# A change to a kernel

A Trainium2 kernel in raw Bass. Each change is traced through the code before it is run; then its result is given, and at the end why.

## The inputs

The reference program's inputs, by name, type and shape:

~~~text
x: float32 [16, 256, 256]
ctx_2048: float32 [16, 256, 512]
mask_BxS2_if0: int32 [16, 256]
mask_BxS2_fk1: float32 [16, 256]
g_xattn: float32 [2]
g_ffn: float32 [2]
L0_xattn_W_in: float32 [256, 256]
L0_xattn_b_in: float32 [256]
L0_xattn_g_res: float32 [256]
L0_xattn_g_init: float32 [512]
L0_ffn_cn_w1: float32 [256, 256]
L0_ffn_cn_b1: float32 [256]
L0_ffn_cn_w2: float32 [256, 128]
L0_ffn_cn_b2: float32 [128]
L0_ffn_cn_w3: float32 [128, 64]
L0_ffn_cn_b3: float32 [64]
L0_ffn_cn_w4: float32 [64, 1]
L0_ffn_cn_b4: float32 [1]
L0_ffn_gc_w1: float32 [256, 128]
L0_ffn_gc_b1: float32 [128]
L0_ffn_gc_w2: float32 [128, 64]
L0_ffn_gc_b2: float32 [64]
L0_ffn_gc_w3: float32 [64, 1]
L0_ffn_gc_b3: float32 [1]
L0_ffn_adaptive_range: float32 [1]
L1_xattn_W_src: float32 [512, 512]
L1_xattn_b_src: float32 [512]
L1_xattn_W_tgt: float32 [256, 256]
L1_xattn_b_tgt: float32 [256]
L1_xattn_W_out: float32 [256, 512]
L1_xattn_b_out: float32 [256]
L1_ffn_U1: float32 [256, 64]
L1_ffn_V1: float32 [64, 1024]
L1_ffn_b1: float32 [1024]
L1_ffn_U2: float32 [1024, 64]
L1_ffn_V2: float32 [64, 256]
L1_ffn_b2: float32 [256]
~~~

## The kernel

This version passes the check below. Parts that the changes do not touch are left out, as marked.

~~~python
import math
from contextlib import ExitStack
import numpy as np
import concourse.bass as bass
from concourse import mybir
F32 = mybir.dt.float32
F32R = mybir.dt.float32r
I32 = mybir.dt.int32
# ... lines 9 to 14 stand in the diff
TS = S // P
DK = D // P
FK = DC // P
GROUP = 512
GT = GROUP // P
NG = B * S // GROUP
HEADS, HD = 8, 32
QH = 4
# ... lines 23 to 25 left out
LANES = 4
ROUND = LANES * CYCLES
ITEMS = NG * CYCLES
LN_EPS = 1e-5
RMS_EPS = 1e-5
LOGP = -0.001
DT = -math.log(-math.expm1(LOGP))
SCALE = 1.0 / math.sqrt(HD)
# ... lines 34 to 41 stand in the diff
    r, m = divmod(slot, ROUND + 1)
    return r * ROUND + m if slot >= 0 and m < ROUND and r < NG // LANES else None
def group_of(m):
# ... lines 45 to 47 left out
def globals_at(slot):
    return [(n, slot - first_slot(n) - 1) for n in range(NG) if 0 <= slot - first_slot(n) - 1 < 3]
def global_slots_before(slot):
    return sum(1 for t in range(slot) if globals_at(t))
SLOTS = first_slot(NG - 1) + ROUND + 1
def need(eng, sem, count):
    if isinstance(count, int) and count <= 0:
        return
    eng.wait_ge(sem, count)
def need_alone(eng, sem, count, passed):
    if isinstance(count, int):
        return need(eng, sem, count)
    eng.wait_ge(sem, count)
    eng.sem_inc(passed, 1)
def over_pairs(eng, n, body):
    body(0, 0)
    body(1, 1)
    with eng.Fori(1, n // 2 - 1) as i:
        body(2 * i, 0)
        body(2 * i + 1, 1)
    body(n - 2, 0)
    body(n - 1, 1)
def beyond(b, n):
    return isinstance(b, int) and b >= n
def is_last(b, n):
    return isinstance(b, int) and b == n - 1
def is_first(b):
    return isinstance(b, int) and b == 0
def build(nc, x, ctx_in, lens, mask, g_xattn, g_ffn, w_in, b_in, g_res, g_init,
# ... lines 77 to 81 left out
    out_dram = out.rearrange("(n c) (k p) d -> n p c k d", c=GROUP // S, p=P)
    with ExitStack() as whole:
        def sb(name, shape, dt=F32, stack=whole):
# ... lines 85 to 91 stand in the diff
        ident = sb("ident", [P, P])
        ones_bf = sb("ones_bf", [P, P], BF16)
        q1_col = sb("q1_col", [P, TS])
# ... lines 95 to 99 left out
        mask_b = sb("mask_b", [P, B, S])
        mask_col = sb("mask_col", [P, B, TS])
# ... lines 102 to 109 left out
        wsrcT = sb("wsrcT", [P, FK, 2 * D])
        wtgtT = sb("wtgtT", [P, DK, D])
# ... lines 112 to 117 stand in the diff
        u2_sb = sb("u2_sb", [P, F // P, RANK])
        v2_sb = sb("v2_sb", [P, D])
# ... lines 120 to 130 left out
        with ExitStack() as st:
# ... lines 132 to 155 left out
            wtgt_raw = sb("wtgt_raw", [P, DK, D], F32, st)
            wout_raw = sb("wout_raw", [P, DK, 2 * D], F32, st)
        with ExitStack() as st:
# ... lines 159 to 184 left out
            b_g1 = sb("b_g1", [P, 2 * LANES], F32, st)
            b_g2 = sb("b_g2", [D // 4, 2 * LANES], F32, st)
# ... lines 187 to 200 stand in the diff
            c_xnTq = sb("c_xnTq", [P, DK, S], F32, st)
            c_kT = sb("c_kT", [P, DK, S], F32, st)
# ... lines 203 to 209 stand in the diff
        with ExitStack() as st:
            sb("c_last", [P, 18 * KB + KB // 2], F32, st)
# ... lines 212 to 218 left out
        s_lens, s_wa, s_wb, s_wc, s_wd = (sem(n) for n in ("lens_in", "weights_a_in", "weights_b_in",
                                                           "weights_c_in", "weights_d_in"))
        s_zero, s_const, s_vconst = sem("ident_zeroed"), sem("pool_consts"), sem("dve_consts")
        s_bchain, s_boundT_ps, s_boundT = sem("bound_chain"), sem("boundT_in_psum"), sem("boundT_copied")
        s_hit, s_cnt, s_end, s_patch = (sem("hits_ready"), sem("hit_counts_in_psum"), sem("ends_ready"),
                                        sem("patches_ready"))
        s_winT_ps, s_winT = sem("w_inT_in_psum"), sem("w_inT_ready")
        s_wT_ps, s_wT = sem("weightT_in_psum"), sem("weightT_copied")
        s_gate, s_scaled = sem("gates_ready"), sem("weights_scaled")
        s_passed = sem("waits_passed")
        s_x0_in, s_x_in = sem("first_x_in"), sem("rest_of_x_in")
        a_ctx_in = [sem(f"a_ctx_in{s}") for s in range(2)]
        a_bn, a_stat, a_ssqd, a_pre, a_scale = (sem("a_" + n) for n in (
            "bn_stats", "moments_ready", "square_sums_ready", "scale_chain", "scales_ready"))
        a_xs_ok, a_xsT_ps, a_xsT_ok, a_u_ok = (sem("a_" + n) for n in (
            "xs_ready", "xsT_in_psum", "xsT_copied", "u_ready"))
        a_z_ok, a_e_ok, a_mT_ok, a_out_ps, a_xb, a_x1 = (sem("a_" + n) for n in (
            "lag_ready", "decay_ready", "mix_ready", "out_in_psum", "bias_added", "x_updated"))
        a_nbn, a_nstat, a_npre, a_next = (sem("a_" + n) for n in (
            "next_bn", "next_moments", "next_chain", "next_stats_ready"))
        b_xn_ok, b_xT_ps, b_o_ok = sem("b_xn_ready"), sem("b_xnT_in_psum"), sem("b_state_ready")
        b_ps = [sem(f"b_layer{i}_in_psum") for i in range(1, 5)]
        b_ok = [sem(f"b_layer{i}_ready") for i in range(1, 5)]
        b_gps, b_gok, b_kbok = sem("b_global_in_psum"), sem("b_global_ready"), sem("b_offset_ready")
        b_mid, b_upd = sem("b_update_chain"), sem("b_cycle_done")
        b_back, b_x2 = sem("b_result_in_psum"), sem("b_x_updated")
        b_nbn, b_nstat, b_npre, b_next = (sem("b_" + n) for n in (
            "next_bn", "next_moments", "next_chain", "next_stats_ready"))
        c_ctx_in = [sem(f"c_ctx_in{s}") for s in range(2)]
        c_xn_ok, c_ctxT_ps, c_ctxT_ok, c_xnT_ps, c_xnTq_ok, c_xnT_ok = (sem("c_" + n) for n in (
            "xn_ready", "ctxT_in_psum", "ctxT_copied", "xnT_in_psum", "xnTq_copied", "xnT_copied"))
        c_k_ps, c_k_ok, c_q_ps, c_q_ok, c_v_ps, c_vraw, c_v_ok = (sem("c_" + n) for n in (
# ... lines 251 to 259 stand in the diff
        c_nbn, c_nstat, c_npre, c_next = (sem("c_" + n) for n in (
            "next_bn", "next_moments", "next_chain", "next_stats_ready"))
        s_v1, d_phi = sem("v1_parts_ready"), sem("d_lowrank_high_ready")
        d_xn_ok, d_xT_ps, d_xT_ok, d_p_ps, d_p_ok, d_h_ps, d_h_ok = (sem("d_" + n) for n in (
            "xn_ready", "xnT_in_psum", "xnT_copied", "lowrank_in_psum", "lowrank_copied",
            "hidden_in_psum", "hidden_ready"))
        d_q_ps, d_q_ok, d_y_ps, d_y_ok, d_xb, d_stored = (sem("d_" + n) for n in (
# ... lines 267 to 279 left out
        loads_c = [
            (wsrc_raw[:], w_src.rearrange("(c p) f -> p c f", p=P)),
            (wtgt_raw[:], w_tgt.rearrange("(c p) f -> p c f", p=P)),
# ... lines 283 to 289 stand in the diff
            (cw2[:], cn_w2.rearrange("(c p) e -> p c e", p=P)), (cw3[:], cn_w3),
            (cw4_col[:], cn_w4), (cb1[:], column(cn_b1)), (cb2[:], column(cn_b2)),
# ... lines 292 to 305 left out
        weight_turns = ([(wsrc_raw, o, f, wsrcT) for f in range(FK) for o in range(FK)]
                        + [(wtgt_raw, o, f, wtgtT) for f in range(DK) for o in range(DK)]
# ... lines 308 to 313 stand in the diff
            need(eng, c_pT_dve, n)
        block = whole.enter_context(nc.Block())
        @block.sync
        def _(sp):
            sp.dma_start(lens_i[:], lens).then_inc(s_lens, 16)
            for dst, src in loads_a:
                sp.dma_start(dst, src, allow_slow_non_contiguous=True).then_inc(s_wa, 16)
            sp.dma_start(a_ctx[0][:], ctx_dram[0]).then_inc(a_ctx_in[0], 16)
            sp.dma_start(a_ctx[1][:], ctx_dram[1]).then_inc(a_ctx_in[1], 16)
            def load_x(q):
                return sp.dma_start(
# ... lines 325 to 329 left out
            def stream_a(b, s):
                need(sp, a_u_ok, b - 1)
                need(sp, a_ssqd, b - 1)
                sp.dma_start(a_ctx[s][:], ctx_dram[b]).then_inc(a_ctx_in[s], 16)
            sp.wait_ge(s_winT_ps, 1)
            sp.wait_ge(s_patch, B)
            parts = ([(s_wb, loads_b[i:i + 3]) for i in range(0, len(loads_b), 3)]
                     + [(s_wc, loads_c[0:1]), (s_wc, loads_c[1:3]), (s_wc, loads_c[3:6]), (s_wc, loads_c[6:])])
            for b in range(2, B):
                stream_a(b, b % 2)
                done, part = parts[b - 4] if 4 <= b < 4 + len(parts) else (s_wb, ())
                for dst, src in part:
                    sp.dma_start(dst, src, allow_slow_non_contiguous=True).then_inc(done, 16)
            for dst, src in loads_d:
                sp.dma_start(dst, src, allow_slow_non_contiguous=True).then_inc(s_wd, 16)
            sp.wait_ge(b_o_ok, 1)
            def stream_c(b, s):
                need(sp, c_ctxT_ps, 2 * (b - 1))
                sp.dma_start(c_ctx[s][:], ctx_dram[b]).then_inc(c_ctx_in[s], 16)
            def stack_c(b, s):
                if isinstance(b, int) and b == 1:
# ... lines 351 to 370 stand in the diff
                             .rearrange("p (c k) d -> p c k d", k=TS)).then_inc(d_stored, 16)
            over_pairs(sp, NG, store)
            sp.wait_ge(d_stored, 16 * NG)
        @block.gpsimd
        def _(pool):
# ... lines 376 to 388 left out
            def next_stats(b, s, tiles, mv, tmp, nstat, npre, nnext, count):
                need_alone(pool, nstat, count, s_passed)
                nc.gpsimd.tensor_scalar(tmp[:], mv[:, :, 1], LN_EPS, None, ALU.add).then_inc(npre, 1)
                nc.gpsimd.tensor_copy(mu[:, bass.ds(tiles * b, tiles)], mv[:, :, 0]).then_inc(nnext, 1)
# ... lines 393 to 395 left out
            def scales_a(b, s):
# ... lines 397 to 399 left out
                nc.gpsimd.tensor_scalar(a_tmp[s][:, 0:TS], a_mv[s][:, :, 1], 1.0 + RMS_EPS,
                                        RMS_EPS * LN_EPS, ALU.mult, ALU.add).then_inc(a_pre, 1)
                need_alone(pool, a_ssqd, b + 1, s_passed)
                nc.gpsimd.tensor_scalar(a_tmp[s][:, TS:2 * TS], a_ssq[s][:], 1.0 / DC, RMS_EPS,
                                        ALU.mult, ALU.add).then_inc(a_pre, 1)
                need(pool, a_pre, 2 * b + 2)
                nc.gpsimd.tensor_tensor(a_scl[s][:], a_tmp[s][:], neg_half[:], ALU.pow).then_inc(a_scale, 1)
            def bias_a(b):
                need(pool, a_xs_ok, b + 1)
                xb = x_sb[:, bass.ds(TS * b, TS), :]
                nc.gpsimd.tensor_tensor(xb, xb, bin_b[:].unsqueeze(1).to_broadcast([P, TS, D]),
                                        ALU.add).then_inc(a_xb, 1)
            pool.wait_ge(s_scaled, 3)
# ... lines 413 to 428 left out
            def bias_c(b):
                need(pool, c_xn_ok, b + 1)
                xb = x_sb[:, bass.ds(TS * b, TS), :]
                nc.gpsimd.tensor_tensor(xb, xb, bout_b[:].unsqueeze(1).to_broadcast([P, TS, D]),
                                        ALU.add).then_inc(c_xb, 1)
            def split_k(b):
                need_alone(pool, c_k_ok, b + 1, s_passed)
                need_alone(pool, c_stack_in, 16 * STACK_DMAS * b, s_passed)
                nc.gpsimd.tensor_copy(c_parts[:, K_HI, :, :], c_kT[:]).then_inc(c_k_split, 1)
                need(pool, c_k_split, 2 * b + 1)
                nc.gpsimd.tensor_tensor(c_parts[:, K_LO, :, :], c_kT[:], c_parts[:, K_HI, :, :].bitcast(F32),
                                        ALU.subtract).then_inc(c_k_split, 1)
            def split_q(b):
# ... lines 442 to 459 stand in the diff
                need(pool, d_xn_ok, n + 1)
                xb = x_sb[:, bass.ds(GT * n, GT), :]
                nc.gpsimd.tensor_tensor(xb, xb, b2_b[:].unsqueeze(1).to_broadcast([P, GT, D]),
                                        ALU.add).then_inc(d_xb, 1)
            over_pairs(pool, NG, bias_d)
        @block.scalar
        def _(act):
# ... lines 467 to 470 left out
            over_pairs(act, B, ends)
# ... lines 472 to 474 left out
            for c in range(DK):
                op = nc.scalar.activation(winT[:, c, :], bank[6][:, c * D:(c + 1) * D], ACT.Copy,
                                          scale=gres_col[:, c:c + 1])
            op.then_inc(s_winT, 1)
            def weights_turned(half):
                for t in WT_HALVES[half]:
# ... lines 481 to 488 stand in the diff
                for k in range(TS):
                    op = nc.scalar.activation(a_junk[s][k][:], a_ctx[s][:, k, :], ACT.Square,
# ... lines 491 to 494 left out
                nc.scalar.activation(a_e[s][:], a_z[s][:], ACT.Exp, scale=-DT).then_inc(a_e_ok, 1)
            def turned_a(b, s):
                need(act, a_xsT_ps, b + 1)
                need(act, a_out_ps, b - 1)
                nc.scalar.copy(a_xsT[s][:].rearrange("p c t -> p (c t)"), bank[s][:]).then_inc(a_xsT_ok, 1)
# ... lines 500 to 512 left out
            def layer_b(layer, slot):
# ... lines 514 to 518 left out
                if layer == 1:
                    for c in range(DK):
                        op = nc.scalar.activation(b_h1[g][:, c, :], bank[2 * g + c][:], ACT.Gelu,
                                                  bias=cb1[:, c:c + 1])
# ... lines 523 to 539 left out
            def globals_b(slot):
# ... lines 541 to 543 left out
                src = bank[2 * (item_at(slot - 1) % LANES) + 1]
# ... lines 545 to 570 left out
            def ctxT_c(b, s, h, src=4):
                need(act, c_ctxT_ps, 2 * b + 2 - h)
                need(act, c_v_ps, b - 1)
                nc.scalar.copy(c_ctxT[s][:, 2 * h:2 * h + 2, :].rearrange("p c t -> p (c t)"),
                               bank[src + h][:]).then_inc(c_ctxT_ok, 1)
            def high_q(b):
                need(act, c_q_ok, b + 1)
                need(act, c_stack_in, 16 * STACK_DMAS * b)
                nc.scalar.copy(c_parts[:, Q_HI, :, :], c_qT[:]).then_inc(c_qhi_ok, 1)
            def xnTq_c(b, src=5):
# ... lines 581 to 583 left out
                nc.scalar.copy(c_xnTq[:].rearrange("p c t -> p (c t)"), bank[src][:]).then_inc(c_xnTq_ok, 1)
            def xnT_c(b, s):
                need(act, c_xnTq_ok, b + 1)
                need(act, c_out_ps, b - 1)
# ... lines 588 to 598 stand in the diff
                n = 2 * b + hg
                for j in range(0, QH, 2):
                    need(act, c_pT_ps, QH * n + j + 1)
                    need(act, c_up_ps, n - 1)
                    nc.scalar.copy(c_pT[hg][:, j, :], bank[j][:]).then_inc(c_pT_act, 1)
            def update_c(b, s, hg):
# ... lines 605 to 610 stand in the diff
                for c in range(DK):
                    op = nc.scalar.copy(d_xnT[s][:, c, :], bank[4 + c][:])
                op.then_inc(d_xT_ok, 1)
            def body_c(b, s):
                last, first, ahead = is_last(b, B), is_first(b), not beyond(b + 2, B)
                exps_c(b, 0, 0)
                exps_c(b, 0, 1)
                if not first:
                    probsT_c(b - 1, 1)
                if not last:
                    high_q(b + 1)
                if ahead:
                    ctxT_c(b + 2, s, 1)
                if not first:
# ... lines 625 to 639 stand in the diff
            high_q(0)
            slot_b(SLOTS - 2)
            ctxT_c(1, 1, 1, 2)
            act.wait_ge(b_nstat, NG)
# ... lines 644 to 649 stand in the diff
            act.wait_ge(s_wd, 16 * len(loads_d))
            def hidden_d(n, j):
# ... lines 652 to 654 left out
                for e in range(2):
                    op = nc.scalar.activation(d_h[j % 2][:, e, :], bank[2 * (j % 2) + e][:],
                                              ACT.Gelu_apprx_tanh, bias=b1_col[:, 2 * j + e:2 * j + e + 1])
# ... lines 658 to 667 left out
        def _(pe):
            mm = nc.tensor.matmul
# ... lines 670 to 675 left out
            def count(b, s):
# ... lines 677 to 688 left out
            def turn_weights(half):
                pe.wait_ge(s_wc, 16 * len(loads_c))
                for t in WT_HALVES[half]:
                    need(pe, s_wT, t - 1)
                    for q in range(4):
                        raw, o, f, _ = weight_turns[4 * t + q]
# ... lines 695 to 707 left out
            def mix_a(b, s):
# ... lines 709 to 712 left out
                for k in range(TS):
                    dst = bank[2 + s][:, k * D:(k + 1) * D]
# ... lines 715 to 756 left out
            def globals_b(slot):
# ... lines 758 to 760 left out
                dst = bank[2 * (item_at(slot - 1) % LANES) + 1]
# ... lines 762 to 804 left out
            pe.wait_ge(s_wT, WT_BANKS)
# ... lines 806 to 812 left out
            def ctxT_c(b, s, h, dst=4):
                need(pe, c_ctx_in[s], 8 * (b - s) + 16)
                need(pe, (c_vraw, c_q_ok)[h], b)
                for c in range(2):
                    for k in range(TS):
                        f = 2 * h + c
# ... lines 819 to 831 stand in the diff
                for c in range(DK):
                    for k in range(TS):
# ... lines 834 to 848 stand in the diff
                    for c in range(DK):
                        op = mm(bank[dst][:, m * S:(m + 1) * S], wtgtT[:, c, m * P:(m + 1) * P],
                                c_xnTq[:, c, :], start=c == 0, stop=c == DK - 1)
# ... lines 852 to 869 stand in the diff
                                bank[j][:, q * S + tc * P:q * S + (tc + 1) * P],
                                c_p[hg][:, tc, j, q * P:(q + 1) * P], ident[:])
                    op.then_inc(c_pT_ps, 1)
            def update_c(b, s, hg):
                scores_free(pe, b, hg + 1)
                need(pe, c_v_ok, b + 1)
                need(pe, c_up_ok, 2 * b + hg)
                for q in range(TS):
                    for j in range(QH):
                        h = QH * hg + j
                        op = mm(bank[6][j * HD:(j + 1) * HD, hg * S:(hg + 1) * S],
                                c_v[s][:, q, h * HD:(h + 1) * HD], c_pT[hg][:, j, q * S:(q + 1) * S],
                                start=q == 0, stop=q == TS - 1)
                op.then_inc(c_up_ps, 1)
            def out_part(s, k, f):
                src = c_xnT[s][:, f, :] if f < DK else c_upT[s][:, f - DK, :]
# ... lines 886 to 906 left out
            def lowrank_d(n, s):
# ... lines 908 to 910 left out
                for c in range(DK):
                    op = mm(bank[4][:], u1_sb[:, c, :], d_xnT[s][:, c, :], start=c == 0, stop=c == DK - 1)
# ... lines 913 to 920 stand in the diff
                    pe.wait_ge(c_vraw, B)
# ... lines 922 to 928 stand in the diff
                    ctxT_c(b + 2, s, 1)
                if not first:
# ... lines 931 to 946 stand in the diff
            ctxT_c(0, 0, 0, 0)
            pe.wait_ge(b_x2, LANES + 2)
            xnT_c(0, 0, 2)
            q_c(0, 0, 3)
            slot_b(SLOTS - 2)
# ... lines 952 to 966 stand in the diff
            out_begin(B - 1, 1)
            update_c(B - 1, 1, 1)
# ... lines 969 to 971 left out
            def hidden_d(n, s, j):
                need(pe, d_p_ok, n + 1)
                need(pe, d_h_ok, 4 * n + j - 1)
                for e in range(2):
                    mm(bank[2 * (j % 2) + e][:], v1_hi[:, 2 * j + e, :], d_pT[s][:], start=True, stop=False)
                    op = mm(bank[2 * (j % 2) + e][:], v1_lo[:, 2 * j + e, :], d_pT[s][:], start=False, stop=True)
# ... lines 978 to 993 left out
            def body_d(n, s):
                first, last = is_first(n), is_last(n, NG)
# ... lines 996 to 1016 left out
        def _(dve):
# ... lines 1018 to 1026 left out
            v.tensor_tensor_scan(bound[:], ones_row[:], lens_f[:], -1.0, ALU.mult, ALU.add).then_inc(s_bchain, 1)
            dve.wait_ge(s_bchain, 3)
            v.tensor_scalar(wrap[:], bound[:], 0.0, float(S), ALU.is_lt, ALU.mult).then_inc(s_vconst, 1)
            dve.wait_ge(s_vconst, 2)
            v.tensor_tensor(bound[:], bound[:], wrap[:], ALU.add).then_inc(s_bchain, 1)
# ... lines 1032 to 1055 left out
            v.tensor_scalar(ginit_b[:], ginit_b[:], math.exp(LOGP), None, ALU.mult).then_inc(s_scaled, 1)
            v.tensor_scalar(bin_b[:], bin_b[:], gates[:, 0:1], None, ALU.mult).then_inc(s_scaled, 1)
            v.tensor_scalar(bout_b[:], bout_b[:], gates[:, 2:3], None, ALU.mult)
            v.tensor_scalar(b2_b[:], b2_b[:], gates[:, 3:4], None, ALU.mult).then_inc(s_scaled, 1)
            dve.wait_ge(s_scaled, 3)
# ... lines 1061 to 1104 left out
            def finish_a(b, s):
# ... lines 1106 to 1108 left out
                v.scalar_tensor_tensor(xb, bank[2 + s][:], gates[:, 0:1], xb, ALU.mult, ALU.add).then_inc(a_x1, 1)
# ... lines 1110 to 1121 left out
            def rows(t, count):
# ... lines 1123 to 1140 left out
            v.tensor_copy(cw4[:], cw4_col[:].to_broadcast([D // 4, P])).then_inc(s_vconst, 1)
            v.tensor_copy(gw3[:], gw3_col[:].to_broadcast([D // 4, P])).then_inc(s_vconst, 1)
            v.tensor_scalar(cb4[:], cb4[:], 0.5, None, ALU.mult).then_inc(s_vconst, 1)
            v.tensor_scalar(gb3[:], gb3[:], 0.5, None, ALU.mult).then_inc(s_vconst, 1)
            v.tensor_scalar(k_tt[:], arange[:], sgn[:], 0.3, ALU.mult, ALU.mult).then_inc(s_vconst, 1)
            v.tensor_scalar(k_gt[:], arange[:], sgn[:], 0.7, ALU.mult, ALU.mult)
            v.tensor_scalar(k_one[:], sgn[:], 0.1, None, ALU.mult).then_inc(s_vconst, 1)
            dve.wait_ge(s_vconst, 8)
            finish_a(B - 1, 1)
            dve.wait_ge(s_wT, WT_BANKS)
# ... lines 1151 to 1153 left out
            def cycle_b(slot):
# ... lines 1155 to 1171 left out
                v.tensor_tensor(b_t1[u][:], b_tt[u][:], b_o[g][:, 0, :], ALU.mult).then_inc(b_mid, 1)
# ... lines 1173 to 1194 left out
            def slot_b(slot):
# ... lines 1196 to 1199 left out
                for n in range(NG):
# ... lines 1201 to 1204 left out
            def xn_c(b, s):
                need(dve, c_xnT_ps, b - 1)
                for k in range(TS):
                    op = v.tensor_scalar(c_xn[s][:, k, :], x_sb[:, bass.ds(TS * b + k, 1), :].rearrange("p o d -> p (o d)"),
                                         mu[:, bass.ds(TS * b + k, 1)], rstd[:, bass.ds(TS * b + k, 1)],
# ... lines 1210 to 1224 stand in the diff
                for m in range(DK):
                    op = v.scalar_tensor_tensor(dst[:, m, :], src_bank[:, m * S:(m + 1) * S], col[:, m:m + 1],
# ... lines 1227 to 1272 stand in the diff
                xb = x_sb[:, bass.ds(TS * b, TS), :].rearrange("p k d -> p (k d)")
                v.scalar_tensor_tensor(xb, bank[7][:], gates[:, 2:3], xb, ALU.mult, ALU.add).then_inc(c_x3, 1)
                next_moments(b, s, c_nbn, c_nstat, c_next, c_x3)
            def xn_d(n, s):
                need(dve, d_xT_ps, n - 1)
                for k in range(GT):
                    t = bass.ds(GT * n + k, 1)
                    op = v.tensor_scalar(d_xn[s][:, k, :], x_sb[:, t, :].rearrange("p o d -> p (o d)"),
                                         mu[:, t], rstd[:, t], ALU.subtract, ALU.mult)
                op.then_inc(d_xn_ok, 1)
            def lowrank_d(n, s):
# ... lines 1284 to 1287 left out
                low = slice(RANK, 2 * RANK)
                v.tensor_tensor(d_pT[s][low, :], bank[4][low, :], d_pT[s][low, :].bitcast(F32),
                                ALU.subtract).then_inc(d_p_ok, 1)
            def begin_d():
                dve.wait_ge(c_stack_in, 16 * STACK_DMAS * B)
                dve.wait_ge(c_xnT_ps, B)
                dve.wait_ge(c_v_ps, B)
                dve.wait_ge(s_wd, 16 * len(loads_d))
                xn_d(0, 0)
                v.tensor_copy(v1_hi[:], v1_sb[:]).then_inc(s_v1, 1)
                dve.wait_ge(s_v1, 1)
# ... lines 1299 to 1334 stand in the diff
                need(dve, d_q_ps, 4 * n + 4)
                need(dve, d_y_ps, 2 * (n - 1))
                v.tensor_copy(d_qT[s][:], bank[6][:]).then_inc(d_q_ok, 1)
            def out_d(n, half):
                need(dve, d_y_ps, 2 * n + half + 1)
                need(dve, d_xb, n + 1)
                xh = x_sb[:, bass.ds(GT * n + 2 * half, 2), :].rearrange("p k d -> p (k d)")
                v.scalar_tensor_tensor(xh, bank[7][:], gates[:, 3:4], xh, ALU.mult, ALU.add).then_inc(d_y_ok, 1)
            def body_d(n, s):
                first, last = is_first(n), is_last(n, NG)
                if not last:
# ... lines 1346 to 1377 left out
~~~

## The check

Each version is built for the chip and then run in the instruction-level simulator with its race detector on. The run must end, and the outputs must be finite and agree with the reference within bounds. A version can fail by a data race, a semaphore race, a deadlock, NaN or inf, wrong values, a read of memory that it has not written, or a refusal by the build. The simulator fills memory that was never written with NaN and refuses most reads of bytes that still belong to an earlier tile. The race detector takes semaphore waits and drains, with what follows from them, as order. Queue order serves between TensorE's matmuls and transposes, except in the row-tile case below; on another engine it does not order a compute instruction's write after an earlier compute instruction's read, whatever the distance. It also counts as data races, when nothing orders them, two engines on one PSUM bank and 32-partition quadrant, reads included; two matmuls from different row tiles of one tiling mode into one bank and quadrant; and two Pool instructions in which different Q7 cores both read or both write the same 16 partitions, the cores being counted from each operand's start partition. A wait on an engine's compute instruction covers its earlier compute instructions. Most reads of SBUF or PSUM bytes last written under another tensor's name are refused, padding included.

## Change 1, to the kernel above

~~~diff
--- before.py
+++ after.py
@@ -9,6 +9,7 @@
 BF16 = mybir.dt.bfloat16
 ALU = mybir.AluOpType
 ACT = mybir.ActivationFunctionType
+AXIS = mybir.AxisListType
 P = 128
 B, S, D, DC = 16, 256, 256, 512
 TILES = B * S // P
@@ -34,8 +35,8 @@
 PARTS = 4
 Q_LO, Q_HI, K_HI, K_LO = range(PARTS)
 GCOL = 8
-V_EARLY = 6
-STACK_DMAS = 3 * QH
+MASK_ROW = 3 * HD
+STACK_DMAS = 3 * QH + 1
 KB = 1024
 MASKED = -1e30
 def item_at(slot):
@@ -85,7 +86,8 @@
             return stack.enter_context(nc.sbuf_tensor(name, shape, dt))
         def sem(name):
             return whole.enter_context(nc.semaphore(name))
-        bank = [whole.enter_context(nc.psum_tensor(f"bank{i}", [P, 512], F32)) for i in range(8)]
+        banks = whole.enter_context(nc.psum_tensor("bank", [P, 8, 512], F32))
+        bank = [banks[:, i, :] for i in range(8)]
         x_sb = sb("x_sb", [P, TILES, D])
         mu = sb("mu", [P, TILES])
         rstd = sb("rstd", [P, TILES])
@@ -112,6 +114,7 @@
         woutT = sb("woutT", [P, 2 * DK, D])
         bk_col = sb("bk_col", [P, DK])
         bq_col = sb("bq_col", [P, DK])
+        neg_row = sb("neg_row", [B, S])
         u1_sb = sb("u1_sb", [P, DK, 2 * RANK])
         v1_sb = sb("v1_sb", [P, F // P, P])
         b1_col = sb("b1_col", [P, F // P])
@@ -187,14 +190,13 @@
             b_gt = sb("b_gt", [P, 2 * LANES], F32, st)
             b_kb = sb("b_kb", [P, 2 * LANES], F32, st)
         with ExitStack() as st:
-            c_s = [sb(f"c_s{h}", [P, TS, QH, S], F32, st) for h in range(2)]
+            sb("c_first", [P, 4 * KB + KB // 2], F32, st)
             c_p = [sb(f"c_p{h}", [P, TS, QH, S], F32, st) for h in range(2)]
             c_pT = [sb(f"c_pT{h}", [P, QH, TS * S], F32, st) for h in range(2)]
             c_xnT = [sb(f"c_xnT{s}", [P, DK, S], F32, st) for s in range(2)]
             c_upT = [sb(f"c_upT{s}", [P, DK, S], F32, st) for s in range(2)]
-            c_neg = [sb(f"c_neg{s}", [P, S], F32, st) for s in range(2)]
-            c_stack = [None, sb("c_stack1", [3 * HD, 2, QH, DK, S], F32R, st)]
-            c_stack[0] = sb("c_stack0", [3 * HD, 2, QH, DK, S], F32R, st)
+            c_stack = [None, sb("c_stack1", [MASK_ROW + 1, 2, QH, DK, S], F32R, st)]
+            c_stack[0] = sb("c_stack0", [MASK_ROW + 1, 2, QH, DK, S], F32R, st)
             c_ctx = [sb(f"c_ctx{s}", [P, TS, DC], F32, st) for s in range(2)]
             c_ctxT = [sb(f"c_ctxT{s}", [P, FK, S], F32, st) for s in range(2)]
             c_xn = [sb(f"c_xn{s}", [P, TS, D], F32, st) for s in range(2)]
@@ -203,7 +205,7 @@
             c_qT = sb("c_qT", [P, DK, S], F32, st)
             c_parts = sb("c_parts", [P, PARTS, DK, S], F32R, st)
             c_v = [sb(f"c_v{s}", [P, TS, D], F32, st) for s in range(2)]
-            c_mx = [sb(f"c_mx{h}", [P, TS, QH], F32, st) for h in range(2)]
+            c_vb = sb("c_vb", [P, TS, D], F32, st)
             c_nmx = [sb(f"c_nmx{h}", [P, TS, QH], F32, st) for h in range(2)]
             c_sum = [sb(f"c_sum{h}", [P, TS, QH], F32, st) for h in range(2)]
             c_inv = [sb(f"c_inv{h}", [P, TS, QH], F32, st) for h in range(2)]
@@ -251,9 +253,9 @@
             "kT_in_psum", "kT_ready", "qT_in_psum", "qT_ready", "v_in_psum", "v_biased", "v_ready"))
         c_k_split, c_qhi_ok, c_qlo_ok, c_stack_in = (sem("c_" + n) for n in (
             "k_parts_ready", "q_high_ready", "q_low_ready", "stacks_in"))
-        c_neg_ok, c_s_ps, c_mx_ok, c_s_ok, c_p_ok, c_inv_ok, c_pn_ok = (sem("c_" + n) for n in (
-            "mask_bias_ready", "scores_in_psum", "max_ready", "scores_ready", "probs_ready",
-            "inverse_sums_ready", "probs_normalised"))
+        c_s_ps, c_mx_ok, c_p_ok, c_inv_ok, c_pn_ok = (sem("c_" + n) for n in (
+            "scores_in_psum", "max_ready", "probs_ready", "inverse_sums_ready", "probs_normalised"))
+        s_neg, s_ones = sem("mask_rows_ready"), sem("stack_ones_ready")
         c_pT_ps, c_pT_act, c_pT_dve, c_up_ps, c_up_ok, c_out_ps, c_xb, c_x3 = (sem("c_" + n) for n in (
             "probsT_in_psum", "even_probsT_copied", "odd_probsT_copied", "update_in_psum",
             "update_copied", "out_in_psum", "bias_added", "x_updated"))
@@ -283,7 +285,7 @@
             (wout_raw[:], w_out.rearrange("(c p) f -> p c f", p=P)),
             (bk_col[:], column(b_src[0:D])), (bq_col[:], column(b_tgt)),
             (mask_b[:], mask.partition_broadcast(P)),
-            (mask_col[:], mask.rearrange("b (k p) -> p b k", p=P)),
+            (mask_col[:], mask.rearrange("b (k p) -> p b k", p=P)), (neg_row[:], mask),
         ]
         loads_b = [
             (cw1[:], cn_w1.rearrange("(c p) e -> p c e", p=P)),
@@ -308,6 +310,8 @@
                         + [(wout_raw, o, f, woutT) for f in range(2 * DK) for o in range(DK)])
         WT_BANKS = len(weight_turns) // 4
         WT_HALVES = (range(WT_BANKS // 2), range(WT_BANKS // 2, WT_BANKS))
+        def scores(tc):
+            return banks[:, 2 * tc:2 * tc + 2, :].rearrange("p i (j t) -> p (i j) t", t=S)
         def scores_free(eng, b, hg):
             n = QH // 2 * (2 * b + hg)
             need(eng, c_pT_act, n)
@@ -351,20 +355,25 @@
                     sp.wait_ge(b_nstat, NG)
                 need_alone(sp, c_k_split, 2 * b + 2, s_passed)
                 need_alone(sp, c_qlo_ok, b + 1, s_passed)
-                need_alone(sp, c_s_ps, 2 * (b - 1), s_passed)
+                need_alone(sp, c_s_ps, 2 * TS * (b - 1), s_passed)
                 for c, (first, step) in enumerate(((Q_HI, K_HI - Q_HI), (Q_LO, K_HI - Q_LO), (Q_HI, K_LO - Q_HI))):
                     for j in range(QH):
                         sp.dma_start(
                             c_stack[s][c * HD:(c + 1) * HD, :, j, :, :].rearrange("p a g t -> p a (g t)").bitcast(F32),
                             c_parts[j * HD:(j + 1) * HD, first:first + step + 1:step, :, :]
                             .rearrange("p a g t -> p a (g t)").bitcast(F32)).then_inc(c_stack_in, 16)
+                sp.dma_start(
+                    c_stack[s][MASK_ROW:MASK_ROW + 1, 1, :, :, :].rearrange("p j g t -> p (j g) t").bitcast(F32),
+                    neg_row[b:b + 1, :].unsqueeze(1).to_broadcast([1, QH * DK, S])).then_inc(c_stack_in, 16)
             def body_stack(b, s):
                 stack_c(b, s)
                 if not beyond(b + 2, B):
                     stream_c(b + 2, s)
             stream_c(0, 0)
             stream_c(1, 1)
-            over_pairs(sp, B, body_stack)
+            sp.wait_ge(s_neg, 1)
+            for b in range(B):
+                body_stack(b, b % 2)
             def store(n, s):
                 need(sp, d_y_ok, 2 * (n + 1))
                 sp.dma_start(out_dram[n], x_sb[:, bass.ds(GT * n, GT), :]
@@ -442,18 +451,26 @@
                 need(pool, c_qhi_ok, b + 1)
                 nc.gpsimd.tensor_tensor(c_parts[:, Q_LO, :, :], c_qT[:], c_parts[:, Q_HI, :, :].bitcast(F32),
                                         ALU.subtract).then_inc(c_qlo_ok, 1)
+            def ones_c(s, before, count):
+                pool.wait_ge(before, count)
+                nc.gpsimd.memset(c_stack[s][MASK_ROW:MASK_ROW + 1, 0, :, :, :].bitcast(F32), 1.0).then_inc(s_ones, 1)
+                pool.wait_ge(s_ones, s + 1)
             def body_c(b, s):
                 if not is_last(b, B):
-                    split_k(b + 1)
                     split_q(b + 1)
                     bias_c(b + 1)
                 if not is_first(b):
                     next_stats(b - 1, 1 - s, TS, n_mv[1 - s], n_tmp[1 - s], c_nstat, c_npre, c_next, b)
+                if not beyond(b + 2, B):
+                    split_k(b + 2)
             split_q(0)
+            ones_c(0, c_qlo_ok, 1)
             split_k(0)
             bias_c(0)
             stats_b(NG - 2)
             stats_b(NG - 1)
+            ones_c(1, b_next, 2 * NG)
+            split_k(1)
             over_pairs(pool, B, body_c)
             next_stats(B - 1, 1, TS, n_mv[1], n_tmp[1], c_nstat, c_npre, c_next, B)
             def bias_d(n, s):
@@ -481,8 +498,9 @@
                     raw, _, f, turned = weight_turns[4 * t]
                     act.wait_ge(s_wT_ps, t + 1)
                     rows = 512 // turned.shape[2]
-                    nc.scalar.copy(turned[:, f:f + rows, :],
-                                   bank[4 + t % 2][:].rearrange("p (f o) -> p f o", f=rows)).then_inc(s_wT, 1)
+                    nc.scalar.activation(turned[:, f:f + rows, :],
+                                         bank[4 + t % 2][:].rearrange("p (f o) -> p f o", f=rows), ACT.Copy,
+                                         scale=SCALE if raw is wtgt_raw else 1.0).then_inc(s_wT, 1)
             def decays_a(b, s):
                 need(act, a_ctx_in[s], 8 * (b - s) + 16)
                 need(act, a_scale, b - 1)
@@ -588,11 +606,11 @@
                 nc.scalar.copy(c_xnT[s][:], c_xnTq[:]).then_inc(c_xnT_ok, 1)
             def exps_c(b, hg, tc):
                 n = 2 * b + hg
-                need(act, c_s_ok, TS * n + tc + 1)
+                need(act, c_mx_ok, TS * n + tc + 1)
                 need(act, c_pT_ps, QH * (n - 1))
                 for j in range(QH):
-                    op = nc.scalar.activation(c_p[hg][:, tc, j, :], c_s[hg][:, tc, j, :], ACT.Exp,
-                                              bias=c_nmx[hg][:, tc, j:j + 1], scale=SCALE,
+                    op = nc.scalar.activation(c_p[hg][:, tc, j, :], scores(tc)[:, j, :], ACT.Exp,
+                                              bias=c_nmx[hg][:, tc, j:j + 1],
                                               accum_out=c_sum[hg][:, tc, j:j + 1])
                 op.then_inc(c_p_ok, 1)
             def probsT_c(b, hg):
@@ -605,6 +623,13 @@
                 need(act, c_up_ps, 2 * b + hg + 1)
                 need(act, c_out_ps, b - 1)
                 nc.scalar.copy(c_upT[s][:, hg, :], bank[6][:, hg * S:(hg + 1) * S]).then_inc(c_up_ok, 1)
+            def v_c(b, s):
+                need(act, c_vraw, b + 1)
+                need(act, c_up_ps, 2 * (b - 1))
+                for k in range(TS):
+                    op = nc.scalar.activation(c_v[s][:, k, :], c_vb[:, k, :], ACT.Copy,
+                                              scale=mask_col[:, bass.ds(b, 1), k])
+                op.then_inc(c_v_ok, 1)
             def xnT_d(n, s):
                 need(act, d_xT_ps, n + 1)
                 need(act, d_p_ps, n - 1)
@@ -625,15 +650,18 @@
                     update_c(b - 1, 1 - s, 1)
                 if last:
                     xnT_d(0, 0)
+                if not last:
+                    v_c(b + 1, 1 - s)
+                if ahead:
+                    ctxT_c(b + 2, s, 0)
                 exps_c(b, 1, 0)
+                exps_c(b, 1, 1)
                 if not last:
                     xnT_c(b + 1, 1 - s)
                 probsT_c(b, 0)
                 if ahead:
                     xnTq_c(b + 2)
-                    ctxT_c(b + 2, s, 0)
                 update_c(b, s, 0)
-                exps_c(b, 1, 1)
             ctxT_c(0, 0, 1, 0)
             ctxT_c(0, 0, 0, 0)
             xnTq_c(0, 2)
@@ -644,6 +672,7 @@
             xnT_c(0, 0)
             ctxT_c(1, 1, 0, 2)
             xnTq_c(1, 0)
+            v_c(0, 0)
             over_pairs(act, B, body_c)
             probsT_c(B - 1, 1)
             update_c(B - 1, 1, 1)
@@ -819,13 +848,14 @@
                         op = nc.tensor.transpose(bank[dst + h][:, c * S + k * P:c * S + (k + 1) * P],
                                                  c_ctx[s][:, k, f * P:(f + 1) * P], ident[:])
                 op.then_inc(c_ctxT_ps, 1)
-            def k_c(b, s, dst=4):
+            def k_c(b, s, dst=4, parts=range(DK)):
                 need(pe, c_ctxT_ok, 2 * b + 2)
-                for m in range(DK):
+                for m in parts:
                     for f in range(FK):
                         op = mm(bank[dst][:, m * S:(m + 1) * S], wsrcT[:, f, m * P:(m + 1) * P],
                                 c_ctxT[s][:, f, :], start=f == 0, stop=f == FK - 1)
-                op.then_inc(c_k_ps, 1)
+                if DK - 1 in parts:
+                    op.then_inc(c_k_ps, 1)
             def xnT_c(b, s, dst=5):
                 need(pe, c_xn_ok, b + 1)
                 need(pe, c_ctxT_ok, 2 * b + 1)
@@ -834,15 +864,13 @@
                         op = nc.tensor.transpose(bank[dst][:, c * S + k * P:c * S + (k + 1) * P],
                                                  c_xn[s][:, k, c * P:(c + 1) * P], ident[:])
                 op.then_inc(c_xnT_ps, 1)
-            def v_c(b, s, first_part, last_part, dst=4):
-                if first_part == 0:
-                    need(pe, c_k_ok, b + 1)
-                for part in range(first_part, last_part):
-                    k, f = divmod(part, FK)
-                    op = mm(bank[dst][:, k * D:(k + 1) * D], c_ctxT[s][:, f, k * P:(k + 1) * P],
-                            wsrcT[:, f, D:2 * D], start=f == 0, stop=f == FK - 1)
-                if last_part == TS * FK:
-                    op.then_inc(c_v_ps, 1)
+            def v_c(b, s, dst=4):
+                need(pe, c_k_ok, b + 1)
+                for k in range(TS):
+                    for f in range(FK):
+                        op = mm(bank[dst][:, k * D:(k + 1) * D], c_ctxT[s][:, f, k * P:(k + 1) * P],
+                                wsrcT[:, f, D:2 * D], start=f == 0, stop=f == FK - 1)
+                op.then_inc(c_v_ps, 1)
             def q_c(b, s, dst=5):
                 need(pe, c_xnTq_ok, b + 1)
                 for m in range(DK):
@@ -852,18 +880,22 @@
                 op.then_inc(c_q_ps, 1)
             def scores_c(b, s, hg):
                 need(pe, c_stack_in, 16 * STACK_DMAS * (b + 1))
+                if isinstance(b, int) and b < 2:
+                    pe.wait_ge(s_ones, b + 1)
                 scores_free(pe, b, hg - 1)
-                need(pe, c_s_ok, TS * (2 * b + hg))
+                need(pe, c_p_ok, TS * (2 * b + hg))
                 for tc in range(TS):
                     for j in range(QH):
-                        op = mm(bank[j][:, tc * S:(tc + 1) * S], c_stack[s][:, 0, j, hg, tc * P:(tc + 1) * P],
+                        op = mm(scores(tc)[:, j, :], c_stack[s][:, 0, j, hg, tc * P:(tc + 1) * P],
                                 c_stack[s][:, 1, j, hg, :], start=True, stop=True)
-                op.then_inc(c_s_ps, 1)
+                    op.then_inc(c_s_ps, 1)
             def probsT_c(b, hg):
-                need(pe, c_pn_ok, 2 * b + hg + 1)
-                n = 2 * b + hg + 2
-                need(pe, c_s_ok, TS * (min(n, 2 * B) if isinstance(n, int) else n))
+                n = 2 * b + hg
                 for j in range(QH):
+                    if j % 2 == 0:
+                        need(pe, c_pn_ok, 2 * n + j // 2 + 1)
+                        later = TS * (n + 1) + j // 2 + 1
+                        need(pe, c_p_ok, min(later, TS * 2 * B) if isinstance(n, int) else later)
                     for q in range(TS):
                         for tc in range(TS):
                             op = nc.tensor.transpose(
@@ -913,8 +945,6 @@
                 op.then_inc(d_p_ps, 1)
             def body_c(b, s):
                 last, first, ahead = is_last(b, B), is_first(b), not beyond(b + 2, B)
-                if not last:
-                    k_c(b + 1, 1 - s)
                 scores_c(b, s, 0)
                 if last:
                     pe.wait_ge(c_q_ok, B)
@@ -922,7 +952,7 @@
                     xnT_d(0, 0)
                 if not last:
                     q_c(b + 1, 1 - s)
-                    v_c(b + 1, 1 - s, 0, V_EARLY)
+                    v_c(b + 1, 1 - s)
                 if not first:
                     probsT_c(b - 1, 1)
                 if ahead:
@@ -931,16 +961,18 @@
                     out_begin(b - 1, 1 - s)
                     update_c(b - 1, 1 - s, 1)
                 scores_c(b, s, 1)
+                if ahead:
+                    ctxT_c(b + 2, s, 0)
                 if not first:
                     out_c(b - 1, 1 - s)
-                if not last:
-                    v_c(b + 1, 1 - s, V_EARLY, TS * FK)
+                if ahead:
+                    k_c(b + 2, s, 4, range(0, 1))
                 if last:
                     lowrank_d(0, 0)
                 probsT_c(b, 0)
                 if ahead:
+                    k_c(b + 2, s, 4, range(1, DK))
                     xnT_c(b + 2, s)
-                    ctxT_c(b + 2, s, 0)
                 update_c(b, s, 0)
             pe.wait_ge(b_x2, LANES + 1)
             ctxT_c(0, 0, 1, 0)
@@ -952,15 +984,16 @@
             k_c(0, 0, 0)
             slot_b(SLOTS - 1)
             pe.wait_ge(c_ctxT_ok, 2)
-            for part in range(TS * FK):
-                k, f = divmod(part, FK)
-                op = mm(bank[1][:, k * D:(k + 1) * D], c_ctxT[0][:, f, k * P:(k + 1) * P],
-                        wsrcT[:, f, D:2 * D], start=f == 0, stop=f == FK - 1)
+            for k in range(TS):
+                for f in range(FK):
+                    op = mm(bank[1][:, k * D:(k + 1) * D], c_ctxT[0][:, f, k * P:(k + 1) * P],
+                            wsrcT[:, f, D:2 * D], start=f == 0, stop=f == FK - 1)
             op.then_inc(c_v_ps, 1)
             ctxT_c(1, 1, 1, 2)
             ctxT_c(1, 1, 0, 2)
             xnT_c(1, 1, 0)
             pe.wait_ge(b_x2, NG)
+            k_c(1, 1)
             pe.wait_ge(c_xnTq_ok, 2)
             over_pairs(pe, B, body_c)
             probsT_c(B - 1, 1)
@@ -1210,15 +1243,14 @@
                                          ALU.subtract, ALU.mult)
                 op.then_inc(c_xn_ok, 1)
             dve.wait_ge(s_wc, 16 * len(loads_c))
+            v.tensor_scalar(neg_row[:], neg_row[:], 0.0, MASKED, ALU.is_equal, ALU.mult).then_inc(s_neg, 1)
+            v.tensor_scalar(bq_col[:], bq_col[:], SCALE, None, ALU.mult).then_inc(s_scaled, 1)
             for slot in range(3, SLOTS - 2):
                 if slot == SLOTS - 4:
                     dve.wait_ge(b_next, 2)
                     xn_c(0, 0)
                     xn_c(1, 1)
                 slot_b(slot)
-            def neg_c(b, s):
-                v.tensor_scalar(c_neg[s][:], mask_b[:, bass.ds(b, 1), :].rearrange("p o t -> p (o t)"), 0.0, MASKED,
-                                ALU.is_equal, ALU.mult).then_inc(c_neg_ok, 1)
             def biased(dst, src_bank, col, b, ps, ok, used, use_count):
                 need(dve, ps, b + 1)
                 need(dve, used, use_count)
@@ -1227,46 +1259,34 @@
                                                 mask_b[:, bass.ds(b, 1), :].rearrange("p o t -> p (o t)"),
                                                 ALU.add, ALU.mult)
                 op.then_inc(ok, 1)
-            def v_c(b, s, src=4):
+            def v_c(b, src=4):
                 need(dve, c_v_ps, b + 1)
-                need(dve, c_up_ps, 2 * (b - 1))
-                v.tensor_tensor(c_v[s][:], bank[src][:].rearrange("p (k d) -> p k d", k=TS),
+                need(dve, c_v_ok, b)
+                v.tensor_tensor(c_vb[:], bank[src][:].rearrange("p (k d) -> p k d", k=TS),
                                 bv_b[:].unsqueeze(1).to_broadcast([P, TS, D]), ALU.add).then_inc(c_vraw, 1)
-                need(dve, c_vraw, b + 1)
-                for k in range(TS):
-                    op = v.tensor_scalar(c_v[s][:, k, :], c_v[s][:, k, :],
-                                         mask_col[:, bass.ds(b, 1), k], None, ALU.mult)
-                op.then_inc(c_v_ok, 1)
             def maxima_c(b, s, hg):
                 n = 2 * b + hg
-                need(dve, c_neg_ok, b + 1)
                 need(dve, c_p_ok, TS * (n - 1))
-                need_alone(dve, c_s_ps, n + 1, s_passed)
                 for tc in range(TS):
-                    for j in range(QH):
-                        op = v.tensor_tensor_reduce(c_s[hg][:, tc, j, :], bank[j][:, tc * S:(tc + 1) * S],
-                                                    c_neg[s][:], 1.0, -3.0e38, ALU.add, ALU.max,
-                                                    c_mx[hg][:, tc, j:j + 1])
-                    op.then_inc(c_mx_ok, 1)
-                    need(dve, c_mx_ok, TS * n + tc + 1)
-                    v.tensor_scalar(c_nmx[hg][:, tc, :], c_mx[hg][:, tc, :], -SCALE, None, ALU.mult)\
-                        .then_inc(c_s_ok, 1)
-            def normalise_c(b, hg):
+                    need_alone(dve, c_s_ps, TS * n + tc + 1, s_passed)
+                    v.tensor_reduce(c_nmx[hg][:, tc, :], scores(tc), AXIS.X, ALU.max, negate=True)\
+                        .then_inc(c_mx_ok, 1)
+            def inverse_c(b, hg):
+                need(dve, c_p_ok, TS * (2 * b + hg) + TS)
+                v.reciprocal(c_inv[hg][:], c_sum[hg][:]).then_inc(c_inv_ok, 1)
+            def normalise_c(b, hg, half):
                 n = 2 * b + hg
-                need(dve, c_p_ok, TS * n + TS)
-                v.reciprocal(c_inv[hg][:], c_sum[hg][:]).then_inc(c_inv_ok, 1)
-                need(dve, c_inv_ok, n + 1)
-                for tc in range(TS):
-                    for j in range(QH):
-                        pr = c_p[hg][:, tc, j, :]
-                        op = v.tensor_scalar(pr, pr, c_inv[hg][:, tc, j:j + 1], None, ALU.mult)
-                op.then_inc(c_pn_ok, 1)
-            def probsT_c(b, hg):
+                if half == 0:
+                    need(dve, c_inv_ok, n + 1)
+                js = slice(2 * half, 2 * half + 2)
+                pr = c_p[hg][:, :, js, :]
+                v.tensor_tensor(pr, pr, c_inv[hg][:, :, js].unsqueeze(3).to_broadcast([P, TS, 2, S]), ALU.mult)\
+                    .then_inc(c_pn_ok, 1)
+            def probsT_c(b, hg, j):
                 n = 2 * b + hg
-                for j in range(1, QH, 2):
-                    need(dve, c_pT_ps, QH * n + j + 1)
-                    need(dve, c_up_ps, n - 1)
-                    v.tensor_copy(c_pT[hg][:, j, :], bank[j][:]).then_inc(c_pT_dve, 1)
+                need(dve, c_pT_ps, QH * n + j + 1)
+                need(dve, c_up_ps, n - 1)
+                v.tensor_copy(c_pT[hg][:, j, :], bank[j][:]).then_inc(c_pT_dve, 1)
             def finish_c(b, s):
                 need(dve, c_out_ps, b + 1)
                 need(dve, c_xb, b + 1)
@@ -1299,36 +1319,44 @@
                 v.tensor_tensor(v1_lo[:], v1_sb[:], v1_hi[:].bitcast(F32), ALU.subtract).then_inc(s_v1, 1)
             def body_c(b, s):
                 last, first = is_last(b, B), is_first(b)
-                if not last:
-                    biased(c_kT, bank[4], bk_col, b + 1, c_k_ps, c_k_ok, c_k_split, 2 * (b + 1))
                 maxima_c(b, s, 0)
                 if last:
                     begin_d()
                 if not last:
                     biased(c_qT, bank[5], bq_col, b + 1, c_q_ps, c_q_ok, c_qlo_ok, b + 1)
-                    neg_c(b + 1, 1 - s)
                 if not beyond(b + 2, B):
                     xn_c(b + 2, s)
+                if not last:
+                    v_c(b + 1)
                 if not first:
-                    probsT_c(b - 1, 1)
-                normalise_c(b, 0)
+                    probsT_c(b - 1, 1, 1)
+                inverse_c(b, 0)
+                normalise_c(b, 0, 0)
+                if not first:
+                    probsT_c(b - 1, 1, 3)
+                normalise_c(b, 0, 1)
                 maxima_c(b, s, 1)
-                if not last:
-                    v_c(b + 1, 1 - s)
-                probsT_c(b, 0)
+                if not first:
+                    finish_c(b - 1, 1 - s)
+                probsT_c(b, 0, 1)
+                inverse_c(b, 1)
+                normalise_c(b, 1, 0)
+                probsT_c(b, 0, 3)
+                normalise_c(b, 1, 1)
                 if last:
                     lowrank_d(0, 0)
-                if not first:
-                    finish_c(b - 1, 1 - s)
-                normalise_c(b, 1)
+                if not beyond(b + 2, B):
+                    biased(c_kT, bank[4], bk_col, b + 2, c_k_ps, c_k_ok, c_k_split, 2 * (b + 2))
+            dve.wait_ge(s_scaled, 4)
             biased(c_qT, bank[3], bq_col, 0, c_q_ps, c_q_ok, c_qlo_ok, 0)
             slot_b(SLOTS - 2)
             biased(c_kT, bank[0], bk_col, 0, c_k_ps, c_k_ok, c_k_split, 0)
             slot_b(SLOTS - 1)
-            v_c(0, 0, 1)
-            neg_c(0, 0)
+            v_c(0, 1)
+            biased(c_kT, bank[4], bk_col, 1, c_k_ps, c_k_ok, c_k_split, 2)
             over_pairs(dve, B, body_c)
-            probsT_c(B - 1, 1)
+            probsT_c(B - 1, 1, 1)
+            probsT_c(B - 1, 1, 3)
             finish_c(B - 1, 1)
             dve.wait_ge(c_next, 2 * B)
             def second_d(n, s):
~~~

### Trace

**Step 1. Hunks in order.**
- `AXIS` alias. `V_EARLY` goes, `MASK_ROW = 96`, `STACK_DMAS` goes 12 to 13.
- One PSUM tensor `banks`, with `bank[i]` as its slices.
- `neg_row` [16, 256] is new. `c_s` and `c_neg` go, pad `c_first` comes. Stacks have 97 rows. `c_mx` goes, `c_vb` comes.
- Semaphores: `c_neg_ok` and `c_s_ok` go, `s_neg` and `s_ones` come. `loads_c` gains one load. `scores(tc)` is banks 2tc and 2tc+1.
- SP: a 13th DMA per item; its loop is unrolled.
- Pool: `ones_c`; `split_k` runs one item earlier.
- ACT: SCALE folded into `wtgtT`; exps read PSUM; ACT `v_c`; new order.
- PE: split `k_c`, whole `v_c`, per-tc `c_s_ps`, per-pair waits in `probsT_c`.
- DVE: `neg_row` and `bq_col` scaled; `tensor_reduce`; `inverse_c`, halved `normalise_c`, per-j `probsT_c`.

**Step 2. SBUF layout.** Does dropping `c_s` move the stacks onto live B-phase bytes? Before `c_stack1` the old sum was 16+16+16+4+4+2 = 58 KiB. `c_first` is 4.5K fp32 elements, 18 KiB: 18+16+16+4+4 = 58. The offsets hold, and `c_last` (74 KiB) still ends where `c_stack1` ends. `neg_row` lifts everything by 1 KiB together; `c_vb` adds 2048 bytes for the 64 of `c_mx`. The grand total needs left-out lines and cannot be formed.

**Step 3. Mask row.** `neg_row` is loaded under `s_wc`; DVE waits `16 * len(loads_c)`, rewrites it and increments `s_neg`; SP waits `s_neg` 1. The destination is `[96:97, 1, ...]`, the K side; the source repeats by step 0, legal for a source. Part pairs start at Q and end at K, so side 0 is Q and gets 1.0. The product adds -1e30 to masked keys. Row 96 side 0 comes from the memset, and PE waits `s_ones, b + 1` for b = 0 and 1. All 97 rows are written before scores read them.

**Step 4. The memset on Pool.** It starts at partition 96, so its cores are counted differently from those of a 128-row instruction: a race if unordered? `ones_c` waits `c_qlo_ok` 1, or `b_next` 2*NG = 16, covering earlier Pool work, then waits its own `s_ones`. Both sides are closed. `c_stack1` lies over B bytes, but `b_next` 16 follows the last moments, and SP waits `b_nstat` for the same bytes. The memset writes an F32 view of an F32R tensor, as the DMAs do; the Trainium skill does not say whether a builder objects.

**Step 5. Stack count.** Could item b+1's DMAs fill the count for item b? `stack_c(b+1)` waits `c_k_split` 2b+4, from `split_k(b+1)`, which waits `16*13*(b+1)`. For b = 0 that is 208, all of item 0. Items never overlap on the semaphore. Reuse of stack s waits `c_s_ps` 4(b-1): for b = 2 that is 4, all of item 0's scores.

**Step 6. Score banks.** TC 0 uses banks 0-1, tc 1 banks 2-3; each matmul output is half a bank and each group is one matmul. DVE reduces tc after `c_s_ps` 2n+tc+1; ACT reads after `c_mx_ok` 2n+tc+1. DVE on banks 2-3 beside ACT on 0-1 is no collision. `probsT_c` for n = 1 (body 1): j=0 waits `c_p_ok` 2*2+1 = 5, the tc 0 exps of n = 2, freeing banks 0-1; j=2 waits 6, freeing 2-3. The last, n = 31, takes min(65, 64) = 64. `scores_c(b, 1)` waits copies 4b by `scores_free`, covering pair 2b-1. Good at first, middle and last trips.

**Step 7. Statistics.** `c_nmx[hg]` rewritten for n after `c_p_ok` 2(n-1), exps of n-2 done. `c_p` and `c_sum` are rewritten after `c_pT_ps` 4(n-1), which follows both normalise halves and so the reciprocal. `c_inv` is rewritten after `c_p_ok` 2n+2, whose exps had that same wait; so DVE's own write-after-read is ordered too. Half 0 waits `c_inv_ok`; PE waits 2n+1 and 2n+2. The broadcast operand has partition plus three dims, both inputs SBUF at partition 0.

**Step 8. Banks 4 and 5.** Body b: `q_c(b+1)` in 5; `v_c(b+1)` in 4 after `c_k_ok` b+2; `ctxT(b+2,1)` in 5 after `c_q_ok` b+2; `ctxT(b+2,0)` in 4 after `c_vraw` b+2; `k_c(b+2)` in 4 after `c_ctxT_ok` 2b+6; `xnT_c(b+2)` in 5. `k_c` part 1's start clears the bits of part 0, whose group is already complete, and the data stays. The prologue `k_c(1, 1)` follows `b_x2` NG and `c_ctxT_ok` 4, so ACT has left bank 4 as well.

**Step 9. V path.** `c_vb` is rewritten after `c_v_ok` b; for item 1 that is 1, from ACT `v_c(0, 0)`. ACT writes `c_v[1-s]` after `c_up_ps` 2b, which covers item b-1. DVE's removed second stage took its `c_up_ps` wait to ACT, the writer now. A per-partition scale on Copy is legal.

**Step 10. Deadlock, body 1.** PE `v_c(2)` needs `c_k_ok` 3, issued at the end of DVE body 0; that needs PE `k_c(2)` in body 0 and `c_k_split` 4 from `split_k(1)` in Pool's prologue, which needs stack 0 in. DVE `probsT_c(0,1,1)` follows `v_c(2)`, matching PE. DVE `finish_c(0)` needs `out_c(0)`, placed before PE `probsT_c(1,0)`, and only exps of (1,1) gate that transpose; their maxima precede `finish_c` on DVE. ACT `ctxT_c(3,..,0)` precedes `exps_c(1,1,..)` while PE `scores_c(1,1)` precedes `ctxT_c(3,..,0)`: no cycle. Pool `split_k(3)` waits 16*13*3, stack 2, whose `split_q(2)` stands earlier in the same body. Prologue: `split_k(1)` waits `c_k_ok` 2, from DVE after `split_k(0)`. It runs through.

**Step 11. Hand-over to D.** In body 15 `begin_d` may write over `c_xnTq`, read by ACT `xnT_c(15)`. `scores_free(15,-1)` waits `c_pT_act` 58, which ACT issues after that copy, and DVE waits those scores. Item 15 uses `c_stack1`, below 74 KiB.

**Step 12. Values.** Turn group 4 alone is `wtgt_raw`, so SCALE reaches only Q weights; `bq_col` is scaled and DVE waits `s_scaled` 4. Exp with bias -max and no scale matches the old formula; `negate=True` is taken as negating the maximum.

**Step 13. Weighing.** No fault follows from the printed lines. The riskiest new accesses are the transposes into banks 0-1 while exps still read scores, closed by the `c_p_ok` wait on `later`, and the Pool memset, closed by its two waits. What remains is the unseen SBUF total and builder rules on F32R. The forecast is a pass.

Verdict before the run: it passes the check (chance of passing: 77 in 100).

### Result

The version passed the check. It also gave the right result on a Trainium2 chip.

## Why change 1 passed

A near version failed with a data race:

~~~text
RaceCondition: Serialization hazard (Pool instruction with Q7 core 6 writing SBUF partitions 96-111 then Pool instruction with Q7 core 0 writing SBUF partitions 96-111): the earlier instruction is Pool instruction #143 and engine Pool is only synchronized with Pool instructions through #140 when the current instruction issues; two Q7 cores both reading, or both writing, the same 16 SBUF partitions at the same time can corrupt data and hang the Pool engine (seen on trn2 hardware). Make the Pool engine wait for the earlier instruction's completion before it issues the current one.
Earlier instruction:
[cut]
~~~

From that version to this one (the hunks that bear on the fault; 7 others are left out):

~~~diff
--- before.py
+++ after.py
@@ -451,6 +452,8 @@
                 nc.gpsimd.tensor_tensor(c_parts[:, Q_LO, :, :], c_qT[:], c_parts[:, Q_HI, :, :].bitcast(F32),
                                         ALU.subtract).then_inc(c_qlo_ok, 1)
-            def ones_c(s):
+            def ones_c(s, before, count):
+                pool.wait_ge(before, count)
                 nc.gpsimd.memset(c_stack[s][MASK_ROW:MASK_ROW + 1, 0, :, :, :].bitcast(F32), 1.0).then_inc(s_ones, 1)
+                pool.wait_ge(s_ones, s + 1)
             def body_c(b, s):
                 if not is_last(b, B):
@@ -462,10 +465,10 @@
                     split_k(b + 2)
             split_q(0)
-            ones_c(0)
+            ones_c(0, c_qlo_ok, 1)
             split_k(0)
             bias_c(0)
             stats_b(NG - 2)
             stats_b(NG - 1)
-            ones_c(1)
+            ones_c(1, b_next, 2 * NG)
             split_k(1)
             over_pairs(pool, B, body_c)
~~~

The easiest place to break is the new `memset` on row 96 of the stack. Its operand starts at partition 96, so Q7 core 0 writes partitions 96-111. In a full-height Pool instruction starting at 0, core 6 writes them. Nothing in Pool's queue order keeps core 0 from starting while core 6 is still busy; the Trainium skill states that consecutive Pool instructions are no barrier between cores.

`pool.wait_ge(before, count)` keeps it right: `c_qlo_ok` 1 is the completion of the subtract in `split_q(0)`, and `b_next` 16 (2 * 8) stands before `ones_c(1)`. `pool.wait_ge(s_ones, s + 1)` closes the other side, before the full-height work that follows.

The near version had neither wait, only the bare `memset`. Its message reports "core 6 writing SBUF partitions 96-111 then ... core 0 writing", with Pool synchronised only through #140 while the earlier instruction is #143. That order is full-height first, memset second, so the missing wait is the leading one. The pair is not named; likely it is the `c_qlo_ok` subtract before `ones_c(0)`. A version with only one of the two waits was not run. The deciding rule comes from the message and the check.

The trace in hindsight. The forecast was right. Step 4 decided it: it saw that cores are counted from partition 96 and closed both sides with the two waits.

Step 10 is false in "only exps of (1,1) gate that transpose": `probsT_c(1, 0)` has n = 2 * 1 + 0 = 2 and also waits `c_pn_ok` 5 and 6, from `normalise_c(1, 0, 0)` and `normalise_c(1, 0, 1)`. Both stand before `finish_c(0, 0)` on DVE, so no cycle forms.

Steps 4 and 11 placed B or D buffers by left-out lines, and step 2 left the SBUF total open. Step 12 took the meaning of `negate=True` on trust. The pass settles the doubts about SBUF space, `negate=True` and the F32 view of F32R, and the chip run gave the right result too.

To carry over. When a Pool instruction with a start partition other than 0 is added, recount its Q7 cores from that start and look for a completion wait both before and after it, against full-height Pool neighbours that write or read the same 16 partitions.
